# Transformer block over inputs plus a top-k adjacency mask

A Trainium2 kernel in raw Bass, and a series of changes to it. Each change is traced through the code, then its result is given.

Four sequences pass through modulated normalisation, sixteen-head attention, an output projection and an MLP. TensorE multiplies split operands as three products in `mm3`, ScalarE takes exponentials and high parts, VectorE takes row statistics and low parts, GpSimd widens transposed probabilities, and the sync queue loads weights and transposes probabilities. Under the heads and output phases of one sequence, VectorE and ScalarE prepare the next one: row softmax into `adj`, sort keys, and a two-level bisection of 16 steps each that finds the threshold for the `KTOP` largest entries. The resulting 0/1 mask is added to `xr` to give `xm`. The engines are ordered by counting semaphores whose targets are computed from sequence, head, tile and step, and dependent VectorE operations are separated by `dve.drain()`.

## The inputs

The reference program's inputs, by name, type and shape:

~~~text
x: float32 [4, 512, 512]
fside_BxSx1_0: float32 [4, 512, 1]
cond_2048: float32 [4, 512]
L1_cond_ada_w: float32 [512, 3072]
L1_cond_ada_b: float32 [3072]
L1_cond_qkv_w: float32 [512, 6144]
L1_cond_qkv_b: float32 [6144]
L1_cond_out_w: float32 [2048, 512]
L1_cond_out_b: float32 [512]
L1_cond_ffn_w1: float32 [512, 2048]
L1_cond_ffn_b1: float32 [2048]
L1_cond_ffn_w2: float32 [2048, 512]
L1_cond_ffn_b2: float32 [512]
~~~

## The kernel

This version passes the check below. Parts that the changes do not touch are left out, as marked.

~~~python
from contextlib import ExitStack
import numpy as np
import concourse.bass as bass
from concourse import mybir
F32 = mybir.dt.float32
F32R = mybir.dt.float32r
I32 = mybir.dt.int32
U16 = mybir.dt.uint16
BF16 = mybir.dt.bfloat16
F16 = mybir.dt.float16
ALU = mybir.AluOpType
ACT = mybir.ActivationFunctionType
AX = mybir.AxisListType
P = 128
B, T, D = 4, 512, 512
H, DH = 16, 128
F = 2048
KTOP = 5120
EPS = 1e-6
SCALE = DH ** -0.5
C = D // P
NT = T // P
KC = F // P
HALF = 1024
QUAD = 4
NHALF = 48
NQKV = 24
NUNIT = 12
STEPS = 32
LEVEL = 16
NCOUNT = T * T // P // 2
EXACT = "counts up to 2048 are exact in float16"
FIRST_TOTAL = 5
HEAD_STEPS = H - FIRST_TOTAL
ROWS = (slice(0, T // 2), slice(T // 2, T))
Y_PIECES = C + 1
LNS = 3
PAIRS = NT // 2
TURNED_IN_V = 13
P_UP, V_DOWN = float(2.0 ** 15), float(2.0 ** -15)
BANKS = {"out": (7, 4, 5, 6, 7), "mlp_out": (4, 5, 6, 7), "mlp_in": (4, 5, 6, 7, 0, 1, 2, 4, 5, 0, 1, 6, 7, 2, 0, 1)}
def mlp_in_users(bank, before=KC):
    return 1 + max((f for f in range(before) if BANKS["mlp_in"][f] == bank), default=-1)
TOP_BIT = float(1 << (LEVEL - 1))
BIG = float(1 << (LEVEL + 1))
FIRST_V, FIRST_S = 992, 1056
SHORT = P * FIRST_S // 2 - KTOP + 0.5
CONSTS = 7
COLS = {}
# ... lines 50 to 54 left out
NCOLS = _at
# ... lines 56 to 61 left out
SLOTS = bisection_slots()
OUT_TILES = NT
BACK_LAST = 7
OUT_HALVES = 6
RANK_SLOT = ("mlp_out", 1, 1)
LN1_SLOT = ("mlp_out", 3, 2)
ADA_STEP = 8
FAR = float(1 << 20)
UNIT = float(2.0 ** -(LEVEL + 1))
HOLD = 7
# ... lines 72 to 82 left out
def v_half(q, j):
    return j if q == 0 else 4 + 6 * (q - 1) + j
def qk_half(h):
    if h < 2:
        return 2 + h
    if h < 14:
        return 4 + 6 * ((h - 2) // 4) + 2 + (h - 2) % 4
    return 24 + h - 14
# ... lines 91 to 95 left out
PLACE = places()
PLACES = [(region, half) for region in range(2) for half in range(2)]
# ... lines 98 to 103 left out
TURN, USES = turns()
PRE = tuple([v_half(1, 0), v_half(1, 1)] + [unit_half(u, j) for u in (6, 7, 8, 9) for j in range(2)])
EARLY = 4
ORDER = [n for n in range(EARLY)] + list(PRE) + [n for n in range(EARLY, NHALF) if n not in PRE]
AT = {n: k for k, n in enumerate(ORDER)}
AHEAD = EARLY + len(PRE)
DESKS = 3
def before_in_place(n, among):
    return sum(m in among for m in range(n) if PLACE[m] == PLACE[n])
GELU_LAG, LOW_LAG = 2, 3
def mlp_place(n):
    return ("mlp_in", n // 4, n % 4) if n < KC else ("mlp_out", 0, n - KC)
def is_t0(t):
    return isinstance(t, int) and t == 0
def count_split(t):
    return FIRST_V if is_t0(t) else NCOUNT
def unit(step):
    return UNIT if step >= LEVEL else 1.0
# ... lines 122 to 130 left out
def is_first(b):
    return isinstance(b, int) and b == 0
def block_kernel(nc, x, cond, weights, ada_w, cols, out):
    ctx = ExitStack()
    with ctx:
# ... lines 136 to 223 left out
        def halves_of(h):
            return halves16[h >= TURNED_IN_V]
        def turned_of(h):
            return turned16[h >= TURNED_IN_V]
        scratch = nc.dram_tensor("split_weights", (NHALF, P, 2, HALF), F32, kind="Internal").ap()
        gate_rows = nc.dram_tensor("gate_rows", (B * 2 * C, P), F32, kind="Internal").ap()
        by_rows = weights[unit_half(8, 0):unit_half(8, 0) + 8].rearrange("(u j) p n -> j p u n", j=2)
        bank = [ctx.enter_context(nc.psum_tensor(f"bank{i}", [P, 512], F32)) for i in range(8)]
        def total(step):
            return bank[6 if step < HEAD_STEPS else 3]
        def sem(name):
            return ctx.enter_context(nc.semaphore(name))
# ... lines 236 to 242 left out
        ada_done = sem("ada_done")
        q_done, k_done, v_done, pv_done = sem("q_done"), sem("k_done"), sem("v_done"), sem("pv_done")
        q_hi, k_hi, v_hi, o_hi = sem("q_hi"), sem("k_hi"), sem("v_hi"), sem("o_hi")
        q_lo, k_lo, v_lo, o_lo = sem("q_lo"), sem("k_lo"), sem("v_lo"), sem("o_lo")
        scores, nbias_ready, exp_done = sem("scores"), sem("nbias_ready"), sem("exp_done")
        rinv_ready, p16_hi, p16_lo = sem("rinv_ready"), sem("p16_hi"), sem("p16_lo")
        turned_in, widened = [sem(f"turned_in{i}") for i in range(NT)], sem("widened")
        y_done, y_gated, y_back = sem("y_done"), sem("y_gated"), sem("y_back")
        var_ready, std_ready, z_ready = sem("var_ready"), sem("std_ready"), sem("z_ready")
        zt_done, xt_full, xt_hi, xt_lo = sem("zt_done"), sem("xt_full"), sem("xt_hi"), sem("xt_lo")
        xt_lo0, xm_first = sem("xt_lo0"), sem("xm_first")
        f_done, g_done, h_hi, h_lo = sem("f_done"), sem("g_done"), sem("h_hi"), sem("h_lo")
        gates_turned, gates_copied = sem("gates_turned"), sem("gates_copied")
# ... lines 256 to 269 left out
        STORE_CREDIT = 16
# ... lines 271 to 275 left out
        def wait_apart(eng, signal, value):
            eng.wait_ge(signal, value)
            eng.sem_inc(waits_met, 1)
# ... lines 279 to 291 left out
        def w_wait(eng, b, n):
            if is_first(b) and n in PRE:
                eng.wait_ge(w_in[PLACE[n]], 16 * (w_credit(PLACE[n]) + before_in_place(n, PRE) + 1))
            elif is_first(b):
                eng.wait_ge(w_ready, AT[n] + 1)
            else:
                eng.wait_ge(w_in[PLACE[n]], b * (16 * USES[PLACE[n]]) + 16 * (TURN[n] + 1))
        @block.sync
        def _(sp):
# ... lines 301 to 373 left out
                wait_apart(sp, y_added, b + 1)
                rows = gate_rows.rearrange("(b k) p -> b (k p)", b=B)
                sp.dma_start(gate_row[:, :, :].rearrange("p k d -> p (k d)"), rows[b:b + 1].to_broadcast([P, 2 * D]))\
                    .then_inc(row_in, 16)
            def turn(b, h):
                k = b * H + h
                for i in range(NT):
                    if k:
                        wait_apart(sp, widened, (k - 1) * NT + i + 1)
                    wait_apart(sp, p16_lo, k * NT + i + 1)
                    sp.dma_start_transpose(turned_of(h)[:, i, :, :],
                                           halves_of(h)[:, i, :, :].rearrange("p a s -> p (a s)"))\
                        .then_inc(turned_in[i], 16)
            def first_sequence():
                load_raw(2, AHEAD + 2)
                for k in range(EARLY):
                    save_split(k)
                wait_apart(sp, xm_ready, 1)
                load_x(1)
                save_gate_rows()
# ... lines 394 to 421 left out
            def sequence(b, last=False):
                load_v(b, 0)
                load_qk(b, 0)
                load_qk(b, 1)
                store(b - 1)
                if not last:
                    wait_apart(sp, xm_ready, b + 1)
                    load_x(b + 1)
                for h in range(2, H):
                    if h >= 3:
                        turn(b, h - 3)
                    if h % QUAD == 2 and h < 14:
                        load_v(b, h // QUAD + 1)
                    if h == 14:
                        load_unit(b, 0)
                    load_qk(b, h)
                turn(b, H - 3)
                load_unit_half(b, 1, 0)
                turn(b, H - 2)
                load_unit_half(b, 1, 1)
                load_unit_half(b, 2, 0)
                turn(b, H - 1)
                if not last:
                    load_x_again(b + 1)
                load_unit_half(b, 3, 0)
                load_unit_half(b, 2, 1)
                load_unit_half(b, 3, 1)
                for u in range(4, 9):
                    load_unit(b, u)
                load_gate_row(b)
                for u in range(9, NUNIT):
                    load_unit(b, u)
# ... lines 454 to 471 left out
        def _(pool):
# ... lines 473 to 487 left out
            def clear_diagonal(t, *tiles):
                for i in tiles:
                    wait_apart(pool, adj_ready, t * NT + i + 1)
                    nc.gpsimd.affine_select(out=adj[:, i, :], in_=adj[:, i, :], compare_op=ALU.not_equal,
                                            fill=minus_inf, base=-i, pattern=[[1, T]],
                                            channel_multiplier=-NT).then_inc(diag_done, 1)
            def split_lo(k):
                region, half = PLACE[ORDER[k]]
                span = slice(half * HALF, (half + 1) * HALF)
                pool.wait_ge(w_hi, k + 1)
                nc.gpsimd.tensor_tensor(w[:, region, 1, span], wraw[:, k % 2, :],
                                        w[:, region, 0, span].bitcast(F32), ALU.subtract)\
                    .then_inc(w_ready, 1)
# ... lines 501 to 512 left out
            def scale_low():
                nc.gpsimd.tensor_scalar(low[:, :], keys16[:, :, 0], UNIT, None, ALU.mult).then_inc(low_scaled, 1)
# ... lines 515 to 542 left out
            def first_sequence():
                at = AHEAD
                for h in range(H):
                    n = len(first_splits(h))
                    for k in range(at, at + max(1, n - 1)):
                        split_lo(k)
                    widen(0, h)
                    for k in range(at + max(1, n - 1), at + n):
                        split_lo(k)
                    at += n
                    if h < 2:
                        clear_diagonal(1, 2 * h, 2 * h + 1)
                for k in range(at, NHALF):
                    if ORDER[k] == unit_half(5, 0):
                        first_rows_lo(0)
                        wait_apart(pool, z_ready, 2 * NT)
                    split_lo(k)
            def widen(b, h):
                k = b * H + h
                for i in range(NT):
                    wait_apart(pool, turned_in[i], 16 * (k + 1))
                    pool.wait_ge(pv_done, b * H + h)
                    nc.gpsimd.tensor_copy(
                        probT[:, :, :, i * P:(i + 1) * P].rearrange("p a j t -> p (a j) t"),
                        turned_of(h)[:, i, :, :]).then_inc(widened, 1)
            clear_diagonal(0, *range(NT))
            pool.wait_ge(cand_ready, 1)
            scale_low()
            for k in range(EARLY):
                split_early(k)
            for k in range(EARLY, AHEAD):
# ... lines 574 to 583 left out
        def _(act_e):
            def topk_exp(t):
                for i in range(NT):
                    act_e.wait_ge(xmax_ready, t * NT + (i + 1))
                    nc.scalar.activation(adj[:, i, :], adj[:, i, :], ACT.Exp, bias=nxmax[:, i:i + 1],
                                         accum_out=nxsum[:, i:i + 1]).then_inc(xexp_done, 1)
            def topk_count(t, step):
                at = count_split(t)
# ... lines 592 to 608 left out
            def ln_root(k, lo=0, hi=NT):
                act_e.wait_ge(var_ready, k + 1)
                nc.scalar.activation(std[:, lo:hi], meanvar[:, lo:hi, 1], ACT.Sqrt, bias=eps[:, :])\
                    .then_inc(std_ready, 1)
            def ln_hi(k, shift, scale1, rows=slice(0, T), root_at=None):
                for c in range(C):
                    if c == root_at:
                        ln_root(k + 1, NT // 2, NT)
                    act_e.wait_ge(zt_done, k * C + (c + 1))
                    nc.scalar.activation(xT[:, 0, c, rows], bank[c][:, rows], ACT.Identity,
                                         bias=shift[:, c:c + 1], scale=scale1[:, c:c + 1]).then_inc(xt_hi, 1)
                    nc.scalar.activation(tmp[:, c, rows], bank[c][:, rows], ACT.Identity,
                                         bias=shift[:, c:c + 1], scale=scale1[:, c:c + 1]).then_inc(xt_full, 1)
# ... lines 622 to 658 left out
            def v_part(b, idx):
                act_e.wait_ge(v_done, b * H + (idx + 1))
                if b and idx == 0:
                    act_e.wait_ge(y2_added, b * OUT_TILES)
                if idx == QUAD:
                    act_e.wait_ge(out_stored, b * 16 + STORE_CREDIT)
                if idx in (2 * QUAD, 3 * QUAD):
                    act_e.wait_ge(pv_done, b * H + idx - QUAD)
                bk = bank[4 + idx] if idx < 4 else bank[7]
                nc.scalar.mul(v[:, (idx // 4) % 2, 0, idx % 4, :], bk[:, :], V_DOWN).then_inc(v_hi, 1)
            def qk_part(b, h):
                act_e.wait_ge(q_done, b * H + (h + 1))
                nc.scalar.activation(qk[:, 0, 0, :], bank[4 if h else 1][:, :], ACT.Identity,
                                     bias=col("bq", h))\
                    .then_inc(q_hi, 1)
                act_e.wait_ge(k_done, b * H + (h + 1))
                nc.scalar.activation(qk[:, 1, 0, :], bank[5 if h else 2][:, :], ACT.Identity,
                                     bias=col("bk", h))\
                    .then_inc(k_hi, 1)
            def head(b, h, last):
                k = b * H + h
                for i in range(NT):
                    act_e.wait_ge(nbias_ready, b * (H * NT) + (h * NT + i + 1))
                    nc.scalar.activation(prob[:, i, :], bank[i][:, :], ACT.Exp, bias=nbias[:, i:i + 1],
                                         scale=SCALE, accum_out=rowsum[:, i:i + 1]).then_inc(exp_done, 1)
                if k:
                    for i in range(NT):
                        act_e.wait_ge(turned_in[i], 16 * k)
                for i in range(NT):
                    act_e.wait_ge(rinv_ready, k * PAIRS + i // 2 + 1)
                    nc.scalar.mul(halves_of(h)[:, i, 0, :], prob[:, i, :], rinv[:, i:i + 1]).then_inc(p16_hi, 1)
                if h + 1 < H:
                    qk_part(b, h + 1)
                if h + 2 < H:
                    split_qk(b, h + 2)
                else:
# ... lines 695 to 705 left out
            def o_part(b, h):
                act_e.wait_ge(pv_done, b * H + (h + 1))
                nc.scalar.activation(act[:, 0, h, :], bank[6][:, :], ACT.Identity, bias=col("bv", h))\
                    .then_inc(o_hi, 1)
# ... lines 710 to 714 left out
            def sequence(b, last=False):
# ... lines 716 to 781 left out
                if not last:
                    ln_hi(b * LNS + LNS + 1, ada1[:, 0:C], ada1[:, C:2 * C])
            act_e.dma_start(small[:, :], cols).then_inc(small_in, 16)
            act_e.dma_start(tb[:, :], cond[0:1, :].to_broadcast([P, T])).then_inc(tb_in, 16)
            act_e.wait_ge(consts_ready, CONSTS)
            nc.scalar.activation(table[:, :], ident[:, 0:1], ACT.Exp)
            topk_exp(0)
            act_e.wait_ge(small_in, 16)
            for step in range(STEPS):
                topk_count(0, step)
# ... lines 792 to 794 left out
            ln_root(0, 0, NT // 2)
            act_e.wait_ge(ada_ready, 1)
            act_e.wait_ge(gates_turned, 1)
            nc.scalar.copy(gate_t[:, :], bank[4][0:B * 2 * C, 0:P]).then_inc(gates_copied, 1)
            for i in range(DESKS):
                act_e.wait_ge(desk_saved[i], 16 * len(range(i, len(PRE), DESKS)))
            ln_hi(0, ada1[:, 0:C], ada1[:, C:2 * C], ROWS[0], C // 2)
            ln_hi(1, ada1[:, 0:C], ada1[:, C:2 * C], ROWS[1])
            sequence(0)
            for b in range(1, B - 1):
                sequence(b)
            sequence(B - 1, last=True)
        @block.vector
        def _(dve):
            V = nc.vector
# ... lines 810 to 820 left out
            def start_level(t, step):
                V.memset(cand[:, :], (TOP_BIT - 0.5) * unit(step)).then_inc(cand_ready, 1)
                dve.drain()
                count(t, step)
            def topk_rowmax(t):
                if t:
                    dve.wait_ge(xn_in, t * 16)
                for i in range(NT):
                    if not t:
                        dve.wait_ge(x0_in[i], 16)
                    V.tensor_reduce(nxmax[:, i:i + 1], adj[:, i, :], AX.X, ALU.max, negate=True)\
                        .then_inc(xmax_ready, 1)
            def scale_s(t):
                src = small[:, COLS["s"][0]:COLS["s"][1]].rearrange("p (b i) -> p b i", b=B)
                for i in range(NT):
                    V.tensor_scalar(scur[:, i:i + 1], src[:, t, i:i + 1], float(np.float32(T ** -0.5)), None, ALU.mult)
            def topk_adj(t, lo, hi):
                dve.wait_ge(xexp_done, t * NT + hi)
                V.reciprocal(rinv[:, lo:hi], nxsum[:, lo:hi])
                dve.drain()
                for i in range(lo, hi):
                    V.tensor_scalar(factor[:, i:i + 1], rinv[:, i:i + 1], scur[:, i:i + 1], None, ALU.mult)
                dve.drain()
                dve.wait_ge(tb_in, t * 16 + 16)
                for i in range(lo, hi):
                    V.scalar_tensor_tensor(adj[:, i, :], tb[:, :], factor[:, i:i + 1], adj[:, i, :],
                                           ALU.mult, ALU.mult).then_inc(adj_ready, 1)
                dve.drain()
            def topk_keys(t, lo, hi):
                for i in range(lo, hi):
                    dve.wait_ge(diag_done, t * NT + i + 1)
                    part = keys[:, i * T:(i + 1) * T]
                    V.tensor_scalar(flip, part, 31, -(1 << 31), ALU.arith_shift_right, ALU.bitwise_or)
                    dve.drain()
                    V.tensor_tensor(part, part, flip, ALU.bitwise_xor)
                    dve.drain()
            def topk_step(t, step):
                topk_move(t, step)
                if step % LEVEL != LEVEL - 1:
                    count(t, step + 1)
            def topk_move(t, step):
                dve.wait_ge(total_ready, t * STEPS + (step + 1))
                bit = TOP_BIT / (1 << step % LEVEL)
                if is_t0(t):
                    move = V.tensor_scalar(cand[:, :], total(step)[:, 0:1], bounds[:, 0:1], bounds[:, 1:2],
                                           ALU.max, ALU.min)
                else:
                    bit *= unit(step)
                    V.tensor_scalar(step_up[:, :], total(step)[:, 1:2], 0.5, float(KTOP - P * NCOUNT // 2) - 0.5,
                                    ALU.mult, ALU.add)
                    dve.drain()
                    V.tensor_scalar(step_up[:, :], total(step)[:, 0:1], step_up[:, :], bit, ALU.is_gt, ALU.mult)
                    dve.drain()
                    move = V.tensor_scalar(cand[:, :], cand[:, :], step_up[:, :], -bit / 2, ALU.add, ALU.add)
                if step != LEVEL - 1:
                    move.then_inc(cand_ready, 1)
                dve.drain()
                if step == LEVEL - 1:
                    if is_t0(t):
                        dve.wait_ge(low_scaled, 1)
                    V.scalar_tensor_tensor(low[:, :], keys16[:, :, 1], cand[:, :], low[:, :], ALU.subtract, ALU.add)
                    dve.drain()
                    start_level(t, step + 1)
                elif step == STEPS - 1:
                    with nc.allow_low_precision(reason=EXACT):
                        V.tensor_scalar(eqm[:, :], low[:, :], cand[:, :], None, op0=ALU.is_equal, op1=ALU.add,
                                        accum_out=n_eq[:, :]).then_inc(ties_counted, 1)
                    dve.drain()
            def topk_mask(t):
                V.tensor_tensor_scan(rank, eqm[:, :], eqm[:, :], 0.0, ALU.add, ALU.max)
                dve.wait_ge(ranks_ready, t + 1)
                V.tensor_scalar(need[:, :], bank[3][:, 0:1], -1.0, float(KTOP - P * NT * T // 2), ALU.mult, ALU.add)
                dve.drain()
                dve.wait_ge(far_ready, t * 2 + 2)
                dve.wait_ge(xr_in, t * 16 + 16)
                V.scalar_tensor_tensor(eqm[:, :], rank, need[:, :], low[:, :], ALU.subtract, ALU.is_le)
                dve.drain()
                if is_t0(t):
                    masked_rows(0, NT // 2).then_inc(xm_first, 1)
                else:
                    masked_rows(0, NT).then_inc(xm_ready, 1)
                dve.drain()
            def masked_rows(lo, hi):
                return V.tensor_tensor(xm[:, lo:hi, :].rearrange("p i d -> p (i d)"),
                                       xr[:, lo:hi, :].rearrange("p i d -> p (i d)"), eqm[:, lo * D:hi * D], ALU.add)
            def row_stats(src, part, lo, hi, tiles=range(NT)):
                for i in tiles:
                    V.bn_stats(stats[:, i, part, :], src[:, i, lo:hi])
            def normalise(k, src, parts, lo=0, hi=NT):
                take_moments(lo, hi, parts)
                scale_rows(k, src, lo, hi)
            def take_moments(lo, hi, parts):
                dve.drain()
                for i in range(lo, hi):
                    ins = V.bn_aggr(meanvar[:, i, :], stats[:, i, 0:parts, :].rearrange("p a s -> p (a s)"))
                ins.then_inc(var_ready, 1)
                dve.drain()
                for i in range(lo, hi):
                    V.tensor_scalar(var[:, i:i + 1], meanvar[:, i, 1:2], EPS, None, ALU.add)
                dve.drain()
            def scale_rows(k, src, lo, hi):
                dve.wait_ge(std_ready, k + 1)
                V.reciprocal(rstd[:, lo:hi], std[:, lo:hi])
# ... lines 924 to 933 left out
            def modulate_lo(k, rows=slice(0, T), done=xt_lo):
                for c in range(C):
                    dve.wait_ge(xt_full, k * C + (c + 1))
                    dve.wait_ge(xt_hi, k * C + (c + 1))
                    V.tensor_tensor(xT[:, 1, c, rows], tmp[:, c, rows], xT[:, 0, c, rows].bitcast(F32),
                                    ALU.subtract).then_inc(done, 1)
            def v_part(b, idx):
                dve.wait_ge(v_hi, b * H + (idx + 1))
                bk = bank[4 + idx] if idx < 4 else bank[7]
                V.scalar_tensor_tensor(v[:, (idx // 4) % 2, 1, idx % 4, :], bk[:, :], V_DOWN,
                                       v[:, (idx // 4) % 2, 0, idx % 4, :].bitcast(F32), ALU.mult, ALU.subtract)\
                    .then_inc(v_lo, 1)
            def biased_lo(dst, src, bias, hi):
                return V.scalar_tensor_tensor(dst, src, bias, hi.bitcast(F32), ALU.add, ALU.subtract)
            def qk_part(b, h):
                dve.wait_ge(q_hi, b * H + (h + 1))
                biased_lo(qk[:, 0, 1, :], bank[4 if h else 1][:, :], col("bq", h), qk[:, 0, 0, :]).then_inc(q_lo, 1)
                dve.wait_ge(k_hi, b * H + (h + 1))
                biased_lo(qk[:, 1, 1, :], bank[5 if h else 2][:, :], col("bk", h), qk[:, 1, 0, :]).then_inc(k_lo, 1)
            def topk_under_head(t, h):
                if h == 0:
                    topk_rowmax(t)
                elif h == 1:
                    scale_s(t)
                    topk_adj(t, 0, 2)
                elif h == 2:
                    topk_adj(t, 2, NT)
                    topk_keys(t, 0, 1)
                elif h == 3:
                    topk_keys(t, 1, 3)
                elif h == 4:
                    topk_keys(t, 3, NT)
                    start_level(t, 0)
                elif h >= FIRST_TOTAL:
                    count(t, h + 1 - FIRST_TOTAL)
            def head(b, h, last):
# ... lines 970 to 972 left out
                    V.reduce_max(rowmax[:, i:i + 1], bank[i][:, :], AX.X)
                    dve.drain()
                    V.tensor_scalar(nbias[:, i:i + 1], rowmax[:, i:i + 1], -SCALE, None, ALU.mult)\
                        .then_inc(nbias_ready, 1)
                if FIRST_TOTAL <= h and not last:
                    topk_move(b + 1, h - FIRST_TOTAL)
                keys_first = is_first(b) and 0 < h < FIRST_TOTAL
                if keys_first:
                    topk_under_head(b + 1, h)
                for pair in range(PAIRS):
                    two = slice(2 * pair, 2 * pair + 2)
                    dve.wait_ge(exp_done, b * (H * NT) + h * NT + 2 * pair + 2)
                    for i in (2 * pair, 2 * pair + 1):
                        V.tensor_scalar(rowsum[:, i:i + 1], rowsum[:, i:i + 1], V_DOWN, None, ALU.mult)
                    dve.drain()
                    V.reciprocal(rinv[:, two], rowsum[:, two]).then_inc(rinv_ready, 1)
                dve.drain()
                for i in range(NT):
                    dve.wait_ge(p16_hi, k * NT + i + 1)
                    V.scalar_tensor_tensor(halves_of(h)[:, i, 1, :], prob[:, i, :], rinv[:, i:i + 1],
                                           halves_of(h)[:, i, 0, :], ALU.mult, ALU.subtract).then_inc(p16_lo, 1)
                if h + 1 < H:
                    qk_part(b, h + 1)
                dve.drain()
                if not last and not keys_first:
                    topk_under_head(b + 1, h)
                if h + QUAD < H:
                    v_part(b, h + QUAD)
                if h:
                    o_part(b, h - 1)
            def o_part(b, h):
                dve.wait_ge(o_hi, b * H + (h + 1))
                biased_lo(act[:, 1, h, :], bank[6][:, :], col("bv", h), act[:, 0, h, :]).then_inc(o_lo, 1)
            def gate(gated, u, bias, gates, bk, rows=slice(0, T)):
                V.tensor_scalar(yT[:, u, rows], bk[:, rows], col(bias, u), gates[:, u:u + 1],
                                ALU.add, ALU.mult).then_inc(gated, 1)
            def hidden_lo(b, f):
                dve.wait_ge(h_hi, b * KC + (f + 1))
                V.tensor_tensor(act[:, 1, f, :], tmp[:, f % 4, :], act[:, 0, f, :].bitcast(F32),
                                ALU.subtract).then_inc(h_lo, 1)
            def sequence(b, last=False):
                src = ada[:, 2 * C:6 * C, b] if isinstance(b, int) else \
# ... lines 1015 to 1022 left out
                def step_at(place):
                    if not last and place in SLOTS:
                        topk_step(b + 1, SLOTS[place])
                def attn_gate(u, half=0):
                    dve.wait_ge(y_done, b * Y_PIECES + (u + 1 + half))
                    gate(y_gated, u, "ob", ada2[:, 0:C], bank[BANKS["out"][u + half]],
                         ROWS[half] if u == C - 1 else slice(0, T))
                def mlp_finish(t):
# ... lines 1031 to 1033 left out
                    dve.drain()
                    V.tensor_tensor(x2[:, t, :], x2[:, t, :], bk[:, :], ALU.add).then_inc(y2_added, 1)
                def add_gated_bias():
                    dve.wait_ge(row_in, b * 16 + 16)
# ... lines 1038 to 1040 left out
                def add_back(u, base, bk, lo=0, hi=NT):
                    part = slice(u * P, (u + 1) * P)
                    return V.tensor_tensor(x2[:, lo:hi, part], base[:, lo:hi, part],
                                           bank[bk][:, 0:(hi - lo) * P].rearrange("p (i j) -> p i j", i=hi - lo),
                                           ALU.add)
                def attn_add(u, half=0):
                    dve.wait_ge(y_back, b * Y_PIECES + (u + 1 + half))
                    if u < C - 1:
                        return add_back(u, xm, u)
                    return add_back(u, xm, BACK_LAST if half else u, half * NT // 2, (half + 1) * NT // 2)
                step_at(("out", 1, 2))
                step_at(("out", 1, 3))
                o_part(b, H - 1)
                if not last:
                    V.tensor_scalar(low[:, :], keys16[:, :, 0], UNIT, None, ALU.mult)
                attn_gate(0)
                attn_gate(1)
                for r in range(4):
                    step_at(("out", 2, r))
                    if r == 1:
                        attn_add(0)
                attn_gate(2)
                attn_add(1)
                attn_gate(3, 0)
                attn_add(2)
                attn_add(3, 0)
                dve.drain()
                row_stats(x2, 0, 0, D, range(0, NT // 2))
                normalise(b * LNS + 2, x2, 1, 0, NT // 2)
                attn_gate(3, 1)
                attn_add(3, 1).then_inc(y_added, 1)
                dve.drain()
                row_stats(x2, 0, 0, D, range(NT // 2, NT))
# ... lines 1074 to 1098 left out
                mlp_finish(OUT_TILES - 1)
            def next_modulation(t):
                src = ada[:, 0:2 * C, t] if isinstance(t, int) else \
                    ada[:, 0:2 * C, bass.ds(t, 1)].rearrange("p c a -> p (c a)")
                V.tensor_copy(ada1[:, :], src)
            topk_rowmax(0)
            dve.wait_ge(small_in, 16)
            scale_s(0)
            topk_adj(0, 0, 2)
            topk_adj(0, 2, NT)
            topk_keys(0, 0, NT)
            start_level(0, 0)
            for step in range(STEPS):
                topk_step(0, step)
            topk_mask(0)
            row_stats(xm, 0, 0, D, range(0, NT // 2))
            take_moments(0, NT // 2, 1)
            masked_rows(NT // 2, NT).then_inc(xm_ready, 1)
            scale_rows(0, xm, 0, NT // 2)
            row_stats(xm, 0, 0, D, range(NT // 2, NT))
            normalise(1, xm, 1, NT // 2, NT)
            modulate_lo(0, ROWS[0])
            modulate_lo(1, ROWS[1])
            V.memset(newt[:, :], 0.0).then_inc(o_lo, 1)
            dve.wait_ge(ada_ready, 1)
            sequence(0)
            for b in range(1, B - 1):
                sequence(b)
            sequence(B - 1, last=True)
        @block.tensor
        def _(pe):
            def mm3(dst, w_hi_ap, w_lo_ap, x_hi_ap, x_lo_ap, first, last):
                pe.matmul(dst, w_hi_ap, x_hi_ap, start=first, stop=False)
                pe.matmul(dst, w_hi_ap, x_lo_ap, start=False, stop=False)
                return pe.matmul(dst, w_lo_ap, x_hi_ap, start=False, stop=last)
# ... lines 1134 to 1154 left out
            def transpose_z(k, tiles=range(NT), chunks=range(C)):
                for i in tiles:
                    pe.wait_ge(z_ready, k * NT + (i + 1))
                    for c in chunks:
                        ins = pe.transpose(bank[c][:, i * P:(i + 1) * P], z[:, i, c * P:(c + 1) * P], ident[:, :])
                        if i == tiles[-1]:
                            ins.then_inc(zt_done, 1)
            def v_mm(bk, m, c):
                part, rows = slice(c * T, (c + 1) * T), slice(m * P, (m + 1) * P)
                return mm3(bk[:, :], xT[:, 0, c, rows], xT[:, 1, c, rows], w[:, 0, 0, part], w[:, 0, 1, part],
                           c == 0, c == C - 1)
            def first_v_tiles(b):
                for c in range(C):
# ... lines 1168 to 1176 left out
                    for m in range(NT - 1):
                        ins = pe.matmul(bank[4 + m][:, :], xT[:, 1, c, m * P:(m + 1) * P], w[:, 0, 0, part],
                                        start=False, stop=c == C - 1)
                        if c == C - 1:
                            ins.then_inc(v_done, 1)
            def v_tiles_by_rows():
                for c in range(C):
                    if c % 2 == 0:
                        w_wait(pe, 0, v_half(0, c // 2))
                    part = slice(c * T, (c + 1) * T)
                    pe.wait_ge(xt_hi, c + 1)
                    for m in range(NT // 2):
                        x_hi = xT[:, 0, c, m * P:(m + 1) * P]
                        pe.matmul(bank[4 + m][:, :], x_hi, w[:, 0, 0, part], start=c == 0, stop=False)
                        pe.matmul(bank[4 + m][:, :], x_hi, w[:, 0, 1, part], start=False, stop=False)
                pe.wait_ge(xt_full, C)
                transpose_z(0, range(NT // 2, NT))
                for c in range(C):
                    part = slice(c * T, (c + 1) * T)
                    pe.wait_ge(xt_lo, c + 1)
                    for m in range(NT // 2):
                        ins = pe.matmul(bank[4 + m][:, :], xT[:, 1, c, m * P:(m + 1) * P], w[:, 0, 0, part],
                                        start=False, stop=c == C - 1)
                        if c == C - 1:
                            ins.then_inc(v_done, 1)
                for c in range(C):
                    pe.wait_ge(xt_hi, C + c + 1)
                    pe.wait_ge(xt_lo, C + c + 1)
                    ins = v_mm(bank[6], NT // 2, c)
                ins.then_inc(v_done, 1)
            def v_tile(b, idx):
                q, m = idx // 4, idx % 4
                if idx >= QUAD:
                    pe.wait_ge(v_lo, b * H + idx)
                for c in range(C):
                    if m == 0 and c % 2 == 0:
                        w_wait(pe, b, v_half(q, c // 2))
                    ins = v_mm(bank[7], m, c)
                ins.then_inc(v_done, 1)
            def qk_proj(b, h):
                w_wait(pe, b, qk_half(h))
                for which, done in ((0, q_done), (1, k_done)):
                    bk = bank[(4 if h else 1) + which]
                    if h == 1:
                        pe.wait_ge(v_lo, b * H + (which + 1))
                    for c in range(C):
                        part = slice((h % 2) * HALF + c * 2 * P + which * P, (h % 2) * HALF + c * 2 * P + which * P + P)
                        ins = mm3(bk[:, :], w[:, 1, 0, part], w[:, 1, 1, part], xT[:, 0, c, :], xT[:, 1, c, :],
                                  c == 0, c == C - 1)
                    ins.then_inc(done, 1)
            def head(b, h, last):
                pe.wait_ge(q_lo, b * H + (h + 1))
                pe.wait_ge(k_lo, b * H + (h + 1))
                if h:
                    pe.wait_ge(exp_done, b * (H * NT) + h * NT)
                for i in range(NT):
                    rows = slice(i * P, (i + 1) * P)
# ... lines 1234 to 1251 left out
            def attend(b, h, step):
                q, m = h // QUAD, h % QUAD
                if m == 0:
                    pe.wait_ge(v_lo, b * H + 4 * (q + 1))
                pe.wait_ge(o_lo, b * H + (h + 1))
                if 0 <= step < HEAD_STEPS:
                    pe.wait_ge(cand_ready, (b + 1) * (STEPS + 1) + (step + 2))
                pe.wait_ge(widened, (b * H + h + 1) * NT)
                for j in range(NT):
                    part = slice(m * P, (m + 1) * P)
                    ins = mm3(bank[6][:, :], v[:, q % 2, 0, j, part], v[:, q % 2, 1, j, part],
                              probT[:, 0, j, :], probT[:, 1, j, :], j == 0, j == NT - 1)
                ins.then_inc(pv_done, 1)
            def transpose_back(b, u, gated, back, tiles=range(NT), half=0):
                pe.wait_ge(gated, b * Y_PIECES + (u + 1 + half))
                for i in tiles:
                    bk, at = (BACK_LAST, i - NT // 2) if half else (u, i)
                    ins = pe.transpose(bank[bk][:, at * P:(at + 1) * P], yT[:, u, i * P:(i + 1) * P], ident[:, :])
                ins.then_inc(back, 1)
            def wide(b, phase, u, lo, hi, done, rows=slice(0, T), half=0):
                for kc in range(lo, hi):
                    if kc % 8 == 0:
                        w_wait(pe, b, unit_half(u, kc // 8))
                    if kc >= KC - 3:
                        pe.wait_ge(o_lo, b * H + (kc + 2))
                    part = slice(kc * P, (kc + 1) * P)
                    ins = mm3(bank[BANKS[phase][u + half]][:, rows], w[:, u % 2, 0, part], w[:, u % 2, 1, part],
                              act[:, 0, kc, rows], act[:, 1, kc, rows], kc == 0, kc == KC - 1)
                    if kc == KC - 1:
                        ins.then_inc(done, 1)
# ... lines 1282 to 1308 left out
            def between(b, place, last):
                if last:
                    return
                if place in SLOTS:
                    take_total(b + 1, SLOTS[place])
                if place == RANK_SLOT:
                    take_ranks(b + 1)
                if place == LN1_SLOT:
                    transpose_z(b * 2 + 2)
# ... lines 1318 to 1364 left out
            def sequence(b, first=False, last=False):
                if first:
                    v_tiles_by_rows()
                else:
                    pe.wait_ge(y2_added, b * OUT_TILES - 1)
                    first_v_tiles(b)
                qk_proj(b, 0)
                if not first:
                    pe.wait_ge(y2_added, b * OUT_TILES)
                v_tile(b, 3)
                for h in range(H):
                    head(b, h, last)
                wide(b, "out", 1, 0, 6, y_done)
                pe.wait_ge(exp_done, b * (H * NT) + H * NT)
                between(b, ("out", 1, 2), last)
                wide(b, "out", 1, 6, 12, y_done)
                between(b, ("out", 1, 3), last)
                wide(b, "out", 1, 12, KC - 1, y_done)
                wide(b, "out", 0, KC - 2, KC - 1, y_done)
                attend(b, H - 1, -1)
                wide(b, "out", 2, 0, 3, y_done)
                wide(b, "out", 0, KC - 1, KC, y_done)
                wide(b, "out", 1, KC - 1, KC, y_done)
                parts = (3, 6, 10, 13, KC) if first else (3, 6, 8, 10, KC)
                ahead = 0 if first else 8
                for r in range(4):
                    wide(b, "out", 2, parts[r], parts[r + 1], y_done)
                    if r == 1:
                        wide(b, "out", 3, 0, ahead // 2, y_done, ROWS[0])
                    if r < 2:
                        transpose_back(b, r, y_gated, y_back)
                    between(b, ("out", 2, r), last)
                    if r == 1:
                        wide(b, "out", 3, ahead // 2, ahead, y_done, ROWS[0])
                wide(b, "out", 3, ahead, KC, y_done, ROWS[0])
                transpose_back(b, 2, y_gated, y_back)
                wide(b, "out", 3, 0, 2, y_done, ROWS[1], 1)
                transpose_back(b, 3, y_gated, y_back, range(0, NT // 2))
                wide(b, "out", 3, 2, KC, y_done, ROWS[1], 1)
                transpose_z(b * 2 + 1, range(0, NT // 2))
                transpose_back(b, 3, y_gated, y_back, range(NT // 2, NT), 1)
                mlp_in(b, last)
                mlp_out(b, last)
            pe.wait_ge(consts_ready, CONSTS)
            c0 = COLS["cond"][0]
            for step in range(STEPS):
                take_total(0, step)
                if step == ADA_STEP:
                    pe.wait_ge(small_in, 16)
                    pe.wait_ge(ada_in, 16 * C)
                if step >= ADA_STEP:
                    m = step - ADA_STEP
                    for c in range(C):
                        ins = pe.matmul(bank[0][:, m * B:(m + 1) * B], adaw[:, c, m * P:(m + 1) * P],
                                        small[:, c0 + c * B:c0 + (c + 1) * B], start=c == 0, stop=c == C - 1)
            ins.then_inc(ada_done, 1)
            take_ranks(0)
            pe.wait_ge(w_ready, 1)
# ... lines 1423 to 1453 left out
def kernel(x, fside_BxSx1_0, cond_2048, L1_cond_ada_w, L1_cond_ada_b, L1_cond_qkv_w, L1_cond_qkv_b,
# ... lines 1455 to 1471 left out
    args = [nc.dram_tensor(name, a.shape, mybir.dt.from_np(a.dtype), kind="ExternalInput").ap()
            for name, a in arrays.items()]
    out = nc.dram_tensor("out", (B, T, D), F32, kind="ExternalOutput").ap()
# ... lines 1475 to 1477 left out
~~~

## The check

Each version is built for the chip and then run in the instruction-level simulator with its race detector on. The run must end, and the outputs must be finite and agree with the reference within bounds. A version can fail by a data race (a PSUM bank conflict among them), a semaphore race, a deadlock, NaN or inf, wrong values, a read of memory that it has not written, or a refusal by the build. The simulator fills memory that was never written with NaN and refuses most reads of bytes that still belong to an earlier tile.

## Change 1, to the kernel above

~~~diff
--- before.py
+++ after.py
@@ -685,7 +685,7 @@
                     for i in range(NT):
                         act_e.wait_ge(turned_in[i], 16 * k)
                 for i in range(NT):
-                    act_e.wait_ge(rinv_ready, k * PAIRS + i // 2 + 1)
+                    act_e.wait_ge(rinv_ready, k + 1)
                     nc.scalar.mul(halves_of(h)[:, i, 0, :], prob[:, i, :], rinv[:, i:i + 1]).then_inc(p16_hi, 1)
                 if h + 1 < H:
                     qk_part(b, h + 1)
@@ -832,14 +832,12 @@
                         .then_inc(xmax_ready, 1)
             def scale_s(t):
                 src = small[:, COLS["s"][0]:COLS["s"][1]].rearrange("p (b i) -> p b i", b=B)
-                for i in range(NT):
-                    V.tensor_scalar(scur[:, i:i + 1], src[:, t, i:i + 1], float(np.float32(T ** -0.5)), None, ALU.mult)
+                V.tensor_scalar(scur[:, :], src[:, t, :], float(np.float32(T ** -0.5)), None, ALU.mult)
             def topk_adj(t, lo, hi):
                 dve.wait_ge(xexp_done, t * NT + hi)
-                V.reciprocal(rinv[:, lo:hi], nxsum[:, lo:hi])
-                dve.drain()
-                for i in range(lo, hi):
-                    V.tensor_scalar(factor[:, i:i + 1], rinv[:, i:i + 1], scur[:, i:i + 1], None, ALU.mult)
+                V.reciprocal(factor[:, lo:hi], nxsum[:, lo:hi])
+                dve.drain()
+                V.tensor_tensor(factor[:, lo:hi], factor[:, lo:hi], scur[:, lo:hi], ALU.mult)
                 dve.drain()
                 dve.wait_ge(tb_in, t * 16 + 16)
                 for i in range(lo, hi):
@@ -976,16 +974,13 @@
                         .then_inc(nbias_ready, 1)
                 if FIRST_TOTAL <= h and not last:
                     topk_move(b + 1, h - FIRST_TOTAL)
+                dve.wait_ge(exp_done, b * (H * NT) + h * NT + NT)
+                V.tensor_scalar(rowsum[:, :], rowsum[:, :], V_DOWN, None, ALU.mult)
+                dve.drain()
+                V.reciprocal(rinv[:, :], rowsum[:, :]).then_inc(rinv_ready, 1)
                 keys_first = is_first(b) and 0 < h < FIRST_TOTAL
                 if keys_first:
                     topk_under_head(b + 1, h)
-                for pair in range(PAIRS):
-                    two = slice(2 * pair, 2 * pair + 2)
-                    dve.wait_ge(exp_done, b * (H * NT) + h * NT + 2 * pair + 2)
-                    for i in (2 * pair, 2 * pair + 1):
-                        V.tensor_scalar(rowsum[:, i:i + 1], rowsum[:, i:i + 1], V_DOWN, None, ALU.mult)
-                    dve.drain()
-                    V.reciprocal(rinv[:, two], rowsum[:, two]).then_inc(rinv_ready, 1)
                 dve.drain()
                 for i in range(NT):
                     dve.wait_ge(p16_hi, k * NT + i + 1)
@@ -994,7 +989,7 @@
                 if h + 1 < H:
                     qk_part(b, h + 1)
                 dve.drain()
-                if not last and not keys_first:
+                if not last:
                     topk_under_head(b + 1, h)
                 if h + QUAD < H:
                     v_part(b, h + QUAD)
@@ -1051,16 +1046,13 @@
                 step_at(("out", 1, 2))
                 step_at(("out", 1, 3))
                 o_part(b, H - 1)
-                if not last:
-                    V.tensor_scalar(low[:, :], keys16[:, :, 0], UNIT, None, ALU.mult)
                 attn_gate(0)
                 attn_gate(1)
                 for r in range(4):
                     step_at(("out", 2, r))
-                    if r == 1:
-                        attn_add(0)
+                    if r in (1, 2):
+                        attn_add(r - 1)
                 attn_gate(2)
-                attn_add(1)
                 attn_gate(3, 0)
                 attn_add(2)
                 attn_add(3, 0)
~~~

The change computes rinv once per head, keeps topk_adj in factor, alters when topk_under_head runs, drops a write of low in sequence, and moves attn_add(1). Two things are to be checked: whether low holds the scaled keys16[:, :, 0] when topk_move adds to it, and whether topk_under_head runs exactly once for each sequence and head.

The removed line wrote `keys16[:, :, 0]` times `UNIT` into `low` after `o_part(b, H - 1)`. Heads 5 to 15 carry bisection steps 0 to 10, and `topk_move` adds to `low` at step 15, after that place. `scale_low` on GpSimd serves sequence 0, behind `cand_ready` 1. Sequence 1 therefore adds to leftovers in `low`: a fault, but one met only after the heads.

In sequence 0, `keys_first` is true for heads 1 to 4, and both calls of `topk_under_head` now run. Head 1's first `topk_adj(1, 0, 2)` raises `adj_ready` from 4 to 6. That releases `clear_diagonal(1, 0, 1)`, which fills `minus_inf` into one element per partition, 128 in each tile.

The second call multiplies the same `adj` tiles again. Its waits, `xexp_done` 6 and `tb_in` 32, are already met, and none is on `diag_done`, so nothing keeps it from reading the infinite diagonal. It also lifts `adj_ready` to 8, meeting the waits for 7 and 8 that guard tiles 2 and 3 before head 2 has multiplied them. `adj` is read with non-finite elements.

Verdict: it produces NaN or inf.

Result: the version produced NaN or inf.

~~~text
NonfiniteError: adj_50 has 128 nonfinite elements, 0.1953125%
~~~

## Change 2, to the kernel above

~~~diff
--- before.py
+++ after.py
@@ -685,7 +685,7 @@
                     for i in range(NT):
                         act_e.wait_ge(turned_in[i], 16 * k)
                 for i in range(NT):
-                    act_e.wait_ge(rinv_ready, k * PAIRS + i // 2 + 1)
+                    act_e.wait_ge(rinv_ready, k + 1)
                     nc.scalar.mul(halves_of(h)[:, i, 0, :], prob[:, i, :], rinv[:, i:i + 1]).then_inc(p16_hi, 1)
                 if h + 1 < H:
                     qk_part(b, h + 1)
@@ -832,14 +832,12 @@
                         .then_inc(xmax_ready, 1)
             def scale_s(t):
                 src = small[:, COLS["s"][0]:COLS["s"][1]].rearrange("p (b i) -> p b i", b=B)
-                for i in range(NT):
-                    V.tensor_scalar(scur[:, i:i + 1], src[:, t, i:i + 1], float(np.float32(T ** -0.5)), None, ALU.mult)
+                V.tensor_scalar(scur[:, :], src[:, t, :], float(np.float32(T ** -0.5)), None, ALU.mult)
             def topk_adj(t, lo, hi):
                 dve.wait_ge(xexp_done, t * NT + hi)
-                V.reciprocal(rinv[:, lo:hi], nxsum[:, lo:hi])
-                dve.drain()
-                for i in range(lo, hi):
-                    V.tensor_scalar(factor[:, i:i + 1], rinv[:, i:i + 1], scur[:, i:i + 1], None, ALU.mult)
+                V.reciprocal(factor[:, lo:hi], nxsum[:, lo:hi])
+                dve.drain()
+                V.tensor_tensor(factor[:, lo:hi], factor[:, lo:hi], scur[:, lo:hi], ALU.mult)
                 dve.drain()
                 dve.wait_ge(tb_in, t * 16 + 16)
                 for i in range(lo, hi):
@@ -976,16 +974,13 @@
                         .then_inc(nbias_ready, 1)
                 if FIRST_TOTAL <= h and not last:
                     topk_move(b + 1, h - FIRST_TOTAL)
+                dve.wait_ge(exp_done, b * (H * NT) + h * NT + NT)
+                V.tensor_scalar(rowsum[:, :], rowsum[:, :], V_DOWN, None, ALU.mult)
+                dve.drain()
+                V.reciprocal(rinv[:, :], rowsum[:, :]).then_inc(rinv_ready, 1)
                 keys_first = is_first(b) and 0 < h < FIRST_TOTAL
                 if keys_first:
                     topk_under_head(b + 1, h)
-                for pair in range(PAIRS):
-                    two = slice(2 * pair, 2 * pair + 2)
-                    dve.wait_ge(exp_done, b * (H * NT) + h * NT + 2 * pair + 2)
-                    for i in (2 * pair, 2 * pair + 1):
-                        V.tensor_scalar(rowsum[:, i:i + 1], rowsum[:, i:i + 1], V_DOWN, None, ALU.mult)
-                    dve.drain()
-                    V.reciprocal(rinv[:, two], rowsum[:, two]).then_inc(rinv_ready, 1)
                 dve.drain()
                 for i in range(NT):
                     dve.wait_ge(p16_hi, k * NT + i + 1)
~~~

The change scales rowsum and computes rinv once per head, before topk_under_head, and lets topk_adj work in factor with whole-slice operations. Two things are to be checked: whether rinv keeps the head's values through topk_under_head until halves_of(h) is written, and whether the rinv_ready count that ScalarE awaits matches one increment per head.

`V.reciprocal(rinv[:, :], rowsum[:, :])` follows a wait for all four `exp_done` increments of the head and a drain. In heads 1 to 4 of sequence 0, `topk_under_head` runs between it and the loop that reads `rinv[:, i:i + 1]`. `topk_adj` used to put its reciprocal in `rinv`; it now writes `factor`, drains, multiplies `factor` by `scur` in place and drains again. `scale_s` writes `scur` ahead of that first drain. A further `dve.drain()` stands before the `halves_of(h)` loop. The next head's reciprocal comes after this loop has waited for `p16_hi` up to `k * NT + 4`, when ScalarE has finished its four reads. `rinv` holds the head's values throughout.

`rinv_ready` rises once per head, so it stands at k before head k and reaches k + 1 with that head's reciprocal. ScalarE awaits exactly `k + 1`. Because VectorE first waited for `exp_done` to reach `b * (H * NT) + h * NT + NT`, this one increment orders all four columns of `rinv` and all four tiles of `prob` before `nc.scalar.mul`.

Verdict: it passes the check.

Result: the version passed the check.

## Change 3, to the kernel above

~~~diff
--- before.py
+++ after.py
@@ -246,7 +246,7 @@
         q_lo, k_lo, v_lo, o_lo = sem("q_lo"), sem("k_lo"), sem("v_lo"), sem("o_lo")
         scores, nbias_ready, exp_done = sem("scores"), sem("nbias_ready"), sem("exp_done")
         rinv_ready, p16_hi, p16_lo = sem("rinv_ready"), sem("p16_hi"), sem("p16_lo")
-        turned_in, widened = [sem(f"turned_in{i}") for i in range(NT)], sem("widened")
+        turned_in, widened = [sem("turned_in0"), sem("turned_in1")], sem("widened")
         y_done, y_gated, y_back = sem("y_done"), sem("y_gated"), sem("y_back")
         var_ready, std_ready, z_ready = sem("var_ready"), sem("std_ready"), sem("z_ready")
         zt_done, xt_full, xt_hi, xt_lo = sem("zt_done"), sem("xt_full"), sem("xt_hi"), sem("xt_lo")
@@ -377,13 +377,14 @@
                     .then_inc(row_in, 16)
             def turn(b, h):
                 k = b * H + h
-                for i in range(NT):
+                for pair in range(PAIRS):
                     if k:
-                        wait_apart(sp, widened, (k - 1) * NT + i + 1)
-                    wait_apart(sp, p16_lo, k * NT + i + 1)
-                    sp.dma_start_transpose(turned_of(h)[:, i, :, :],
-                                           halves_of(h)[:, i, :, :].rearrange("p a s -> p (a s)"))\
-                        .then_inc(turned_in[i], 16)
+                        wait_apart(sp, widened, (k - 1) * PAIRS + pair + 1)
+                    wait_apart(sp, p16_lo, k * NT + 2 * (pair + 1))
+                    sp.dma_start_transpose(
+                        turned_of(h)[:, 2 * pair:2 * pair + 2, :, :].rearrange("p i n t -> p (i n) t"),
+                        halves_of(h)[:, 2 * pair:2 * pair + 2, :, :].rearrange("p i a s -> p (i a s)"))\
+                        .then_inc(turned_in[pair], 16)
             def first_sequence():
                 load_raw(2, AHEAD + 2)
                 for k in range(EARLY):
@@ -559,12 +560,13 @@
                     split_lo(k)
             def widen(b, h):
                 k = b * H + h
-                for i in range(NT):
-                    wait_apart(pool, turned_in[i], 16 * (k + 1))
+                for pair in range(PAIRS):
+                    wait_apart(pool, turned_in[pair], 16 * (k + 1))
                     pool.wait_ge(pv_done, b * H + h)
+                    rows = slice(2 * pair * P, 2 * (pair + 1) * P)
                     nc.gpsimd.tensor_copy(
-                        probT[:, :, :, i * P:(i + 1) * P].rearrange("p a j t -> p (a j) t"),
-                        turned_of(h)[:, i, :, :]).then_inc(widened, 1)
+                        probT[:, :, :, rows].rearrange("p a j (i t) -> p i (a j) t", i=2),
+                        turned_of(h)[:, 2 * pair:2 * pair + 2, :, :]).then_inc(widened, 1)
             clear_diagonal(0, *range(NT))
             pool.wait_ge(cand_ready, 1)
             scale_low()
@@ -682,8 +684,8 @@
                     nc.scalar.activation(prob[:, i, :], bank[i][:, :], ACT.Exp, bias=nbias[:, i:i + 1],
                                          scale=SCALE, accum_out=rowsum[:, i:i + 1]).then_inc(exp_done, 1)
                 if k:
-                    for i in range(NT):
-                        act_e.wait_ge(turned_in[i], 16 * k)
+                    for pair in range(PAIRS):
+                        act_e.wait_ge(turned_in[pair], 16 * k)
                 for i in range(NT):
                     act_e.wait_ge(rinv_ready, k * PAIRS + i // 2 + 1)
                     nc.scalar.mul(halves_of(h)[:, i, 0, :], prob[:, i, :], rinv[:, i:i + 1]).then_inc(p16_hi, 1)
@@ -830,16 +832,14 @@
                         dve.wait_ge(x0_in[i], 16)
                     V.tensor_reduce(nxmax[:, i:i + 1], adj[:, i, :], AX.X, ALU.max, negate=True)\
                         .then_inc(xmax_ready, 1)
-            def scale_s(t):
+                dve.wait_ge(small_in, 16)
                 src = small[:, COLS["s"][0]:COLS["s"][1]].rearrange("p (b i) -> p b i", b=B)
-                for i in range(NT):
-                    V.tensor_scalar(scur[:, i:i + 1], src[:, t, i:i + 1], float(np.float32(T ** -0.5)), None, ALU.mult)
+                V.tensor_scalar(scur[:, :], src[:, t, :], float(np.float32(T ** -0.5)), None, ALU.mult)
             def topk_adj(t, lo, hi):
                 dve.wait_ge(xexp_done, t * NT + hi)
                 V.reciprocal(rinv[:, lo:hi], nxsum[:, lo:hi])
                 dve.drain()
-                for i in range(lo, hi):
-                    V.tensor_scalar(factor[:, i:i + 1], rinv[:, i:i + 1], scur[:, i:i + 1], None, ALU.mult)
+                V.tensor_tensor(factor[:, lo:hi], rinv[:, lo:hi], scur[:, lo:hi], ALU.mult)
                 dve.drain()
                 dve.wait_ge(tb_in, t * 16 + 16)
                 for i in range(lo, hi):
@@ -954,7 +954,6 @@
                 if h == 0:
                     topk_rowmax(t)
                 elif h == 1:
-                    scale_s(t)
                     topk_adj(t, 0, 2)
                 elif h == 2:
                     topk_adj(t, 2, NT)
@@ -982,8 +981,7 @@
                 for pair in range(PAIRS):
                     two = slice(2 * pair, 2 * pair + 2)
                     dve.wait_ge(exp_done, b * (H * NT) + h * NT + 2 * pair + 2)
-                    for i in (2 * pair, 2 * pair + 1):
-                        V.tensor_scalar(rowsum[:, i:i + 1], rowsum[:, i:i + 1], V_DOWN, None, ALU.mult)
+                    V.tensor_scalar(rowsum[:, two], rowsum[:, two], 1.0 / P_UP, None, ALU.mult)
                     dve.drain()
                     V.reciprocal(rinv[:, two], rowsum[:, two]).then_inc(rinv_ready, 1)
                 dve.drain()
@@ -1102,8 +1100,6 @@
                     ada[:, 0:2 * C, bass.ds(t, 1)].rearrange("p c a -> p (c a)")
                 V.tensor_copy(ada1[:, :], src)
             topk_rowmax(0)
-            dve.wait_ge(small_in, 16)
-            scale_s(0)
             topk_adj(0, 0, 2)
             topk_adj(0, 2, NT)
             topk_keys(0, 0, NT)
@@ -1256,7 +1252,7 @@
                 pe.wait_ge(o_lo, b * H + (h + 1))
                 if 0 <= step < HEAD_STEPS:
                     pe.wait_ge(cand_ready, (b + 1) * (STEPS + 1) + (step + 2))
-                pe.wait_ge(widened, (b * H + h + 1) * NT)
+                pe.wait_ge(widened, (b * H + h + 1) * PAIRS)
                 for j in range(NT):
                     part = slice(m * P, (m + 1) * P)
                     ins = mm3(bank[6][:, :], v[:, q % 2, 0, j, part], v[:, q % 2, 1, j, part],
~~~

The change transposes and widens probability tiles in pairs, with two turned_in semaphores, folds scale_s into topk_rowmax, and merges small column operations. Two things are to be checked: whether every wait on turned_in and widened counts pairs as they are now signalled, and whether each paired transpose and copy puts its blocks at the right places of probT for both turned_of buffers.

Each head issues two transposes, and each adds 16 to its own `turned_in[pair]`. GpSimd waits for `16 * (k + 1)`, and ScalarE waits for `16 * k` on both before refilling `halves_of(h)`. `widened` rises twice per head: the sync queue waits for `(k - 1) * PAIRS + pair + 1` before overwriting a pair, and `attend` waits for `(b * H + h + 1) * PAIRS`. `p16_lo` still rises per tile, and the pair waits for `k * NT + 2` and `k * NT + 4`, which covers its two tiles. All these counts agree.

The source flattens as `p (i a s)`: 2·2·512 columns, or sixteen 128-wide blocks numbered i·8 + a·4 + j. The destination flattens as `p (i n) t`, with eight n per i, so block numbers match. `widen` reads it as i, n, t and writes `probT` as `p i (a j) t`, with `(i t)` covering columns `2 * pair * P` onward. The same indexing serves both `turned_of` buffers.

`scur` is now written in `topk_rowmax`, and the drain inside `topk_adj` precedes its use. `1.0 / P_UP` equals `V_DOWN`.

Verdict: it passes the check.

Result: the version passed the check.

## Change 4, on top of change 2

~~~diff
--- before.py
+++ after.py
@@ -974,13 +974,15 @@
                         .then_inc(nbias_ready, 1)
                 if FIRST_TOTAL <= h and not last:
                     topk_move(b + 1, h - FIRST_TOTAL)
-                dve.wait_ge(exp_done, b * (H * NT) + h * NT + NT)
-                V.tensor_scalar(rowsum[:, :], rowsum[:, :], V_DOWN, None, ALU.mult)
-                dve.drain()
-                V.reciprocal(rinv[:, :], rowsum[:, :]).then_inc(rinv_ready, 1)
                 keys_first = is_first(b) and 0 < h < FIRST_TOTAL
                 if keys_first:
                     topk_under_head(b + 1, h)
+                for pair in range(PAIRS):
+                    two = slice(2 * pair, 2 * pair + 2)
+                    dve.wait_ge(exp_done, b * (H * NT) + h * NT + 2 * pair + 2)
+                    V.tensor_scalar(rowsum[:, two], rowsum[:, two], 1.0 / P_UP, None, ALU.mult)
+                    dve.drain()
+                    V.reciprocal(rinv[:, two], rowsum[:, two]).then_inc(rinv_ready, 1)
                 dve.drain()
                 for i in range(NT):
                     dve.wait_ge(p16_hi, k * NT + i + 1)
~~~

The change moves the rowsum scaling and the reciprocal after topk_under_head and does them per pair of tiles, signalling rinv_ready after each pair. Two things are to be checked: whether all accumulated sums in rowsum[:, two] are complete when the pair is scaled, and whether ScalarE's wait for rinv_ready at k + 1 implies that the rinv column it reads belongs to the current head.

Each `nc.scalar.activation` of the head accumulates into one column of `rowsum` and then raises `exp_done`. VectorE waits for `b * (H * NT) + h * NT + 2 * pair + 2`: 2 before columns 0 and 1, 4 before columns 2 and 3 of head 0. The sums of a pair are complete when it is scaled, and `1.0 / P_UP` equals `V_DOWN`.

`rinv_ready` now rises twice per head, while ScalarE still waits for `k + 1`. In head 0 that is 1, reached after pair 0, when VectorE has seen only `exp_done` 2. ScalarE's loop passes the same wait for i = 2 and issues `nc.scalar.mul` on `prob[:, 2, :]`. That tile's exponential is ScalarE's own third one of the head, and the awaited increment vouches only for the first two, so the read of `prob` is unordered against its write. The Trainium skill, page "VectorE: DVE Perf Modes", says issue order does not make a same-engine read after a write safe.

The same instruction takes `rinv[:, 2:3]`, which pair 1 may have yet to compute. From head 1 on, earlier heads have already supplied 2k, at least k + 1, so the wait holds nothing back.

Verdict: it fails with a data race.

Result: the version failed with a data race.

~~~text
RaceCondition: Single-core race (core 0)
READ(prob_57) without proper synchronization with prior op WRITE(prob_57) which is Activation instruction #72, but this READ is only synchronized with Activation instructions through #71.
Prior Instruction I-3548 : ACT Activation wait:S[nbias_ready]>=3 out=[dt.float32@prob_57_set+1024:[[2048, 128], [1, 512]], dt.float32@rowsum_89_set+2:[[4, 128], [1, 1]]] in=[dt.float32@bank2_set:[[512, 128], [1, 512]], dt.float32@nbias_86_set+2:[[4, 128], [1, 1]], 0.08838834764831845, 0] func=ActivationFunctionType.Exp  update:S[exp_done]++1
[cut]
~~~
